# A change to a kernel

A Trainium2 kernel in raw Bass. Each change is traced through the code before it is run; then its result is given, and at the end why.

## The inputs

From the reference program:

~~~python
kernel_name = 'mk_conv_preact_d2_conv_nchw32_f63137'
_drawn_inputs = setup_inputs
def setup_inputs(seed: int = 0):
    np.random.seed(seed)
    _w = jnp.asarray
    def _rec_inputs():
        import jax
        import jax.numpy as jnp
        _gk = jax.random.key(seed)
        x = 7.22e-05 + 1 * jax.random.normal(jax.random.fold_in(_gk, 1), (4, 32, 256, 256), jnp.float32)
        return x
    x = _rec_inputs()
    def _L0_conv_setup():
        import jax, jax.numpy as jnp
        import numpy as np
        PI = np.pi
        EPS_A = 0.0001
        def _frft_1d(x, a):
            a = jnp.clip(a, EPS_A, 2.0 - EPS_A)
            N = x.shape[-1]
            x = jnp.fft.ifftshift(x, axes=-1)
            alpha = a * PI / 2.0
            tan_a2 = jnp.tan(a * PI / 4.0)
            sin_a = jnp.sin(alpha)
            n = jnp.arange(N, dtype=jnp.float32) - N // 2
            c1 = jnp.exp(-1j * PI * n ** 2 * tan_a2 / N)
            c2 = jnp.exp(-1j * PI * n ** 2 / (N * sin_a))
            y = jnp.fft.ifft(jnp.fft.fft(x * c1, axis=-1) * c2, axis=-1)
            y = y * c1 / jnp.sqrt(jnp.abs(sin_a) + 1e-12)
            return jnp.fft.fftshift(y, axes=-1)
        def _frft2d(x, ax, ay):
            y = _frft_1d(x, ay)
            y = jnp.swapaxes(_frft_1d(jnp.swapaxes(y, -1, -2), ax), -1, -2)
            return y
        key = jax.random.key(seed)
        kx, = jax.random.split(key, 1)
        B, C, H, W = (4, 32, 256, 256)
        x = jax.random.normal(kx, (B, C, H, W), dtype=jnp.float32)
        alpha = jnp.float32(0.5)
        w = jnp.zeros((C, 2 * C), dtype=jnp.float32)
        w = w.at[jnp.arange(C), jnp.arange(C)].set(1.0)
        return {'x': x, 'alpha': alpha, 'w': w}
    _L0_conv_all = _L0_conv_setup()
    _L0_conv_in = {k: v for k, v in _L0_conv_all.items() if k in ('alpha', 'w', )}
    del _L0_conv_all
    def _L1_conv_setup():
        import jax, jax.numpy as jnp
        import numpy as np
        key = jax.random.key(seed)
        k1, k2 = jax.random.split(key)
        x = jax.random.normal(k1, (8, 32, 252, 252), dtype=jnp.float32)
        weight = jax.random.normal(k2, (32, 32, 5, 5), dtype=jnp.float32)
        return {'x': x, 'weight': weight}
    _L1_conv_all = _L1_conv_setup()
    _L1_conv_in = {k: v for k, v in _L1_conv_all.items() if k in ('weight', )}
    del _L1_conv_all
    return {
        "x": x,
        "L0_conv_alpha": _L0_conv_in["alpha"],
        "L0_conv_w": _L0_conv_in["w"],
        "L1_conv_weight": _L1_conv_in["weight"],
    }
def setup_inputs(seed=0):
    import zlib
    import numpy as np
    out = dict(_drawn_inputs(seed))
    spreads = {}
    factors = {}
    for name, (base, spread) in spreads.items():
        noise = np.random.default_rng([zlib.crc32(name.encode()), seed]).standard_normal(out[name].shape)
        drawn = base * np.exp(spread * noise) if base else spread * noise
        out[name] = jnp.asarray(drawn.astype(out[name].dtype))
    for name, factor in factors.items():
        out[name] = (out[name] * factor).astype(out[name].dtype)
    return out
~~~

## The kernel

This version passes the check below. Parts that the changes do not touch are left out, as marked.

~~~python
from contextlib import ExitStack
import numpy as np
import concourse.bass as bass
from concourse import mybir
P = 128
F32 = mybir.dt.float32
F16 = mybir.dt.float16
I32 = mybir.dt.int32
ALU = mybir.AluOpType
ACT = mybir.ActivationFunctionType
AX_X = mybir.AxisListType.X
PI = float(np.float32(np.pi))
# ... lines 13 to 23 left out
def frft_conv_kernel(nc, x, alpha, grid_sq, dft_cos, dft_sin, mix_w, conv_w, tap, quad_mean, out, x1_dram):
    B, C, H, W = x.shape
    Q = P // C
    NPAIR = C // 2
    NB = H // P
    EW, OW = W // 2 + 1, W // 2 - 1
    NBLK = H // Q + 1
    NUNIT = NBLK // 2 + 1
    HALF = NUNIT // 2
    ROWS = (HALF * 2 * Q, HALF * 2 * Q + Q)
    RMAX = ROWS[1]
    EXT = H + 4
    WP = W + 4
# ... lines 37 to 41 left out
    CB = 5
    assert P == Q * C and NB == 2 and NBLK == 65 and NUNIT == 33 and NOUT == 2 * HALF
    with ExitStack() as ctx:
# ... lines 45 to 47 left out
        arena = sb("arena", [P, 8 * RMAX * C // 2])
        Zflat = arena[:, :].bitcast(F16).rearrange("p (l n) -> p l n", l=8)
        Z = arena[:, :].bitcast(F16).rearrange("p (t k r c) -> p t k r c", t=2, k=4, c=C)
        dft = arena[:, 0:1024].rearrange("p (s k m) -> p s k m", s=2, k=2)
        kern = arena[:, 1024:3072].rearrange("p (s k n) -> p s k n", s=2, k=2)
        part_tmp = arena[:, 3072:6144].rearrange("p (i n) -> p i n", n=256)
        parts = arena[:, 6144:7680].rearrange("p (j n) -> p j n", j=3)
        g_sum = arena[:, 7680:8192]
        grid = arena[:, 8192:8712].rearrange("p (i n) -> p i n", i=2)
# ... lines 57 to 67 left out
        raw = sb("raw", [P, 2, 2, NB, W])
        fold = sb("fold", [P, 2, 2, 2, NB, P])
        split = sb("split", [P, 4, 2, 2, 2, NB, P], F16)
        res = sb("res", [P, 4, 2, W])
        trf = sb("trf", [P, 4, 2, 2, W])
        odd = sb("odd", [P, 2, 2, 2 * OW])
        sq = sb("sq", [P, 2, 2, 2, W])
        convw_raw = sq[:, :].rearrange("p a b c w -> p (a b c w)")[:, 0:3 * KT * P]\
            .rearrange("p (s k m) -> p s k m", s=3, k=KT)
        mag = sb("mag", [P, 4, 2, W])
# ... lines 78 to 83 stand in the diff
        sc = sb("sc", [P, 16])
        bst1 = sb("bst1", [P, C, 6])
        mv1 = sb("mv1", [P, NPAIR, 2])
        gn1 = sb("gn1", [P, 6, NPAIR])
        bst2 = sb("bst2", [P, NBLK, 6])
        gn2 = sb("gn2", [P, 16])
        wmax = sb("wmax", [P, 3])
        names = """primed consts_in first_in0 first_in1 parts_done gcol_hi gcol_lo gcol_ready setup_p setup_v setup_a setup_mm g_ready mid_in link raw_in0 raw_in1 norm_own norm_done raw_n raw_hi raw_lo
# ... lines 92 to 98 stand in the diff
        x1_out = [S[f"x1_out{i}"] for i in range(4)]
        st_in = [S["st_in0"], S["st_in1"]]
        first_in = [S["first_in0"], S["first_in1"]]
        cv_out = [S["cv_out0"], S["cv_out1"]]
# ... lines 103 to 109 left out
        PRIME = {"raw_n": 2, "raw_lo": 2, "s1_free": 4, "y_free": 2, "cv_free": 2, "cv_part": 2, "cv_out0": 64, "cv_out1": 64,
                 "st1_done": 2, "xc_lo": 1, "w_ready": 1, "x1_out0": 16, "x1_out1": 16, "x1_out2": 16, "x1_out3": 16}
        def wait(eng, name, n):
            eng.wait_ge(S[name], n + PRIME.get(name, 0))
# ... lines 114 to 116 left out
        def walk(eng, step, n, start, ahead):
            for u, pair in ((0, Pair(0, 0, 0, 0)), (1, Pair(1, 1, 0, 0)), (2, None)):
                start(u)
                step(u, u, pair)
            with eng.Fori(0, 3) as i:
# ... lines 122 to 127 left out
        class Half:
            def __init__(self, b, h, conv, stats):
                self.b, self.h, self.conv, self.stats = b, h, conv, stats
                self.n = HALF + h
                self.first = b * NUNIT + HALF * h
                self.pairs = (b * 2 + h) * NPAIR
                self.chans = (b * 2 + h) * C
                self.rows = ROWS[h]
            def has(self, v):
# ... lines 137 to 146 stand in the diff
                    return None
                return p
        def batches(eng, half, last_conv):
            def batch(b, conv, stats):
                half(Half(b, 0, conv, stats))
                half(Half(b, 1, conv, stats))
            batch(0, False, True)
            with eng.Fori(1, B - 1) as b:
                batch(b, True, True)
            batch(B - 1, True, False)
            last_conv()
        def after(hf):
            if hf.h == 0:
                return Half(hf.b, 1, hf.conv, hf.stats)
            return Half(hf.b + 1, 0, True, True) if hf.stats else None
        GCOL = ((0, 0, EW), (3 * EW, 1, OW))
        def gcol_part(j):
            base, first, n = GCOL[j]
            part = parts[:, j, :].rearrange("p (i n) -> p i n", i=2)[:, :, first:first + n]
            return (part, *(Gcol[:, t, base + n:base + 3 * n].rearrange("p (i n) -> p i n", i=2) for t in range(2)))
# ... lines 167 to 173 left out
        def _(sp):
            sp.dma_start(grid[:, 0, :], grid_sq).then_inc(S["consts_in"], 16)
            sp.dma_start(sc[:, 0:1], alpha.to_broadcast([P, 1])).then_inc(S["consts_in"], 16)
            sp.dma_start(dft[:, 0, :, :], dft_cos.rearrange("(k p) m -> p k m", p=P)).then_inc(S["consts_in"], 16)
            sp.dma_start(dft[:, 1, :, :], dft_sin.rearrange("(k p) m -> p k m", p=P)).then_inc(S["consts_in"], 16)
            sp.dma_start(mixw[:, :, :], mix_w).then_inc(S["consts_in"], 16)
            sp.dma_start(tapm[:, :, :], tap).then_inc(S["consts_in"], 16)
            sp.dma_start(quadm[:, :], quad_mean).then_inc(S["consts_in"], 16)
            sp.dma_start(convw_raw[:, 0:2], conv_w).then_inc(S["w_in"], 16)
            def load_stats(b, p):
                wait(sp, "st1_done", b * C + 2 * p)
                for k in range(2):
                    sp.dma_start(stat_in[:, k, :], x_stat[bass.ds(b, 1), :, bass.ds(2 * p + k, 1), :]
                                 .rearrange("b p c n -> (b p) (c n)")).then_inc(st_in[k], 16)
            def load_raw(hf, g, k, free=False):
                if not free:
                    wait(sp, "raw_n", hf.pairs + g - 1)
                sp.dma_start(raw[:, k, :, :, :], x_rows[bass.ds(hf.b, 1), :, bass.ds(2 * g, 2), :, :]
                             .rearrange("b p c k w -> (b p) c k w")).then_inc(raw_in[k], 16)
            sp.wait_ge(S["primed"], 1)
            for g in range(C // 4):
                if g >= 2:
                    wait(sp, "st1_done", 4 * (g - 1))
                sp.dma_start(four_channels(g % 2), x_stat[0, :, 4 * g:4 * g + 4, :]).then_inc(first_in[g % 2], 16)
            sp.wait_ge(S["g_ready"], 2)
            sp.wait_ge(S["setup_p"], 1)
            for r, (t, im) in enumerate(((0, 0), (0, 0), (1, 0), (0, 1), (0, 1), (1, 1))):
                first = neg_mid[0:1, t, :] if im else Grow[0:1, t, 1, 0, 1:1 + EW]
                second = Grow[0:1, t, 1, 0 if im else 1, 1:1 + EW]
                sp.dma_start(Gmid[r:r + 1, 0:EW], first).then_inc(S["mid_in"], 16)
                sp.dma_start(Gmid[r:r + 1, EW:2 * EW], second).then_inc(S["mid_in"], 16)
            def load_res(hf, u, s):
                b, h = hf.b, hf.h
                per = 9 if s == 0 else 8
                wait(sp, f"x1_out{s}", b * (16 * per) + 64 * h + 4 * (u - s))
                for q in range(Q):
                    row = 8 * u + (q - 1 + 8 * HALF * h)
                    if isinstance(u, int) and u == 0 and h == 0 and q == 0:
                        rows = x[bass.ds(b, 1), :, 1:4:2, :]
                    elif isinstance(u, int) and u == HALF:
                        r = [H - 1, H - 2, H - 3, 2][q]
                        rows = x[bass.ds(b, 1), :, r:r + 1, :]
                    else:
# ... lines 217 to 226 stand in the diff
                    sp.dma_start(out[bass.ds(cb, 1), :, bass.ds(16 * c + (4 * k + q), 2, step=8), :]
                                 .rearrange("b c r w -> (b c) r w"), outs[C * q:C * q + C, k, :, :])\
                      .then_inc(cv_out[k], 16)
            def load_weights(cb):
                sp.wait_ge(S["u_done"], (cb + 1) * NUNIT)
                sp.dma_start(convw_raw[:, 0:2], conv_w).then_inc(S["w_in"], 16)
            def start_conv(cb):
                for s in range(4):
                    wait(sp, f"x1_out{s}", (cb + 1) * (16 * (9 if s == 0 else 8)))
                load_chunk(cb, 0)
# ... lines 237 to 242 left out
            def half(hf):
                b = hf.b
                if hf.h == 0 and hf.conv:
                    load_weights(b - 1)
                with sp.Fori(0, NPAIR // 2 - 2) as i:
                    for k in range(2):
                        load_raw(hf, 2 * i + (k + 4), k)
                if hf.h == 0 and hf.conv:
                    start_conv(b - 1)
                load_res(hf, 0, 0)
                sp.wait_ge(S["s1_free"], hf.chans + C + 4)
                for r, (t, ri) in enumerate(((0, 0), (1, 0), (0, 0), (0, 1), (1, 1), (0, 1))):
# ... lines 255 to 261 stand in the diff
                        load_stats(b + 1, u - 3)
                    if hf.has(u - 1) and not (isinstance(u, int) and u == 1):
                        load_res(hf, u - 1, (s + 3) % 4)
                    if hf.has(u - 3):
                        v, t, m = u - 3, (s + 1) % 4, hf.blocks(u - 3)
# ... lines 267 to 287 stand in the diff
            for k in range(4):
                ahead(Half(0, 0, False, True), k)
            batches(sp, half, last)
        @block.gpsimd
        def _(pool):
# ... lines 293 to 298 left out
            for j in range(2):
                part, hi, lo = gcol_part(j)
                ins = nc.gpsimd.tensor_tensor(lo, part, hi, ALU.subtract)
            ins.then_inc(S["gcol_lo"], 1)
            def pair_lo(hf, g, k):
                pool.wait_ge(S["raw_hi"], hf.pairs + g + 1)
                nc.gpsimd.tensor_tensor(split[:, k, 1], fold[:, k % 2], split[:, k, 0], ALU.subtract)\
                    .then_inc(S["raw_lo"], 1)
# ... lines 307 to 322 stand in the diff
                with pool.Fori(0, NPAIR // 4 - 1) as i:
                    for k in range(4):
# ... lines 325 to 330 stand in the diff
                        n = hf.blocks(u)
                        pool.wait_ge(S["sq_done"], hf.first + u + 1)
                        nc.gpsimd.tensor_tensor(sq[:, s % 2, 0, 0:n], sq[:, s % 2, 0, 0:n], sq[:, s % 2, 1, 0:n], ALU.add)\
# ... lines 334 to 337 left out
                        nc.gpsimd.tensor_tensor(ang[:, t, 0:m], trf[:, t, 0:m, 0, :], sq[:, t % 2, 0, 0:m], ALU.mult)\
                            .then_inc(S["u_done"], 1)
                    if hf.has(u):
# ... lines 341 to 356 stand in the diff
        @block.scalar
        def _(act):
            A = nc.scalar
            act.wait_ge(S["setup_v"], 1)
            A.activation(grid[:, 0, :], grid[:, 1, :], ACT.Sin).then_inc(S["setup_a"], 1)
            act.wait_ge(S["setup_v"], 2)
            A.activation(grid[:, 1, :], grid[:, 1, :], ACT.Sin).then_inc(S["setup_a"], 1)
            act.wait_ge(S["parts_done"], 1)
            for j in range(2):
                part, hi, lo = gcol_part(j)
                ins = A.copy(hi, part)
            ins.then_inc(S["gcol_hi"], 1)
            act.wait_ge(S["gcol_lo"], 1)
            for j in range(2):
                _, hi, lo = gcol_part(j)
                for im, to in zip((hi[:, 1, :], lo[:, 1, :]), minus_im(j)):
                    ins = A.activation(to, im, ACT.Copy, scale=-1.0)
            ins.then_inc(S["gcol_ready"], 1)
            def root_of_variance1(b):
                act.wait_ge(S["st1_v"], b * 3 + 3)
                A.activation(gn1[:, 3, :], gn1[:, 1, :], ACT.Sqrt).then_inc(S["st1_a"], 1)
            def root_of_variance2(cb):
                act.wait_ge(S["gn2_v"], cb * 4 + 3)
                A.activation(gn2[:, 5:6], gn2[:, 4:5], ACT.Sqrt).then_inc(S["gn2_a"], 1)
            def pair_hi(hf, g, k):
                wait(act, "raw_n", hf.pairs + g + 1)
                A.copy(split[:, k, 0], fold[:, k % 2]).then_inc(S["raw_hi"], 1)
            def normalise(hf, g, k):
                act.wait_ge(S["link1"], (hf.b + 1) * LINKS1)
# ... lines 386 to 394 stand in the diff
                A.activation(outs[:, k, :, :], psum[:, 5 + 2 * k, :].rearrange("p (j w) -> p j w", j=2),
                             ACT.Identity, bias=gn2[:, 8:9], scale=gn2[:, 9:10]).then_inc(S["cv_part"], 1)
            def ahead(hf, k):
# ... lines 398 to 405 left out
            def half(hf):
                def product_hi(c, s):
                    act.wait_ge(S["s1_mm"], hf.chans + c + 1)
                    A.activation(Z[:, 0, :, 0:hf.rows, bass.ds(c, 1)].rearrange("p k r c -> p k (r c)"),
                                 rows_of(s, hf.rows), ACT.Copy, scale=1.0 / G_SCALE).then_inc(S["z_hi"], 1)
                def pair(g, k):
# ... lines 412 to 414 left out
                    if not isinstance(g, int) or g + AHEAD + 1 < NPAIR:
# ... lines 416 to 418 left out
                turns = 1 if hf.h == 0 and hf.conv else 0
                for k in range(4 * turns):
                    pair(k, k)
                if turns:
                    root_of_variance2(hf.b - 1)
                with act.Fori(turns, NPAIR // 4 - 1) as i:
                    for k in range(4):
                        pair(4 * i + k, k)
                pair(NPAIR - 4, 0)
                if hf.h == 0 and hf.conv:
                    chunk_hi(hf.b - 1, 0, 0)
                for c in range(C - 2 * AHEAD, C):
                    product_hi(c, c % 4)
                def angle(u, s):
                    if hf.has(u - 2):
                        v, t, m = u - 2, (s + 2) % 4, hf.blocks(u - 2)
                        act.wait_ge(S["u_done"], hf.first + v + 1)
                        A.activation(ang[:, t, 0:m], ang[:, t, 0:m], ACT.Arctan).then_inc(S["at_done"], 1)
                        A.activation(trf[:, t, 0:m, 1, :], trf[:, t, 0:m, 1, :], ACT.Sign).then_inc(S["sgn_done"], 1)
                def roots(u, s):
                    if hf.has(u):
                        n = hf.blocks(u)
                        wait(act, "y_free", hf.first + u + 1)
                        A.activation(sq[:, s % 2, 0, 0:n], trf[:, s, 0:n, 0, :], ACT.Square)
                        A.activation(sq[:, s % 2, 1, 0:n], trf[:, s, 0:n, 1, :], ACT.Square).then_inc(S["sq_done"], 1)
                        act.wait_ge(S["sum_done"], hf.first + u + 1)
# ... lines 445 to 450 stand in the diff
                        k = 2 * (s % 2)
                        A.copy(odd[:, s % 2, 0:n, :], psum[:, k:k + n, 2 * EW:512])
                        A.copy(trf[:, s, 0:n, :, 0:EW:EW - 1], psum[:, k:k + n, 0:2 * EW]
# ... lines 454 to 464 stand in the diff
                walk(act, step, hf.n, start, lambda k: ahead(after(hf), k))
            def last():
                root_of_variance2(B - 1)
# ... lines 468 to 477 stand in the diff
            for k in range(4):
                ahead(Half(0, 0, False, True), k)
            batches(act, half, last)
        @block.vector
        def _(dve):
# ... lines 483 to 518 left out
            link(V.tensor_scalar(sc[:, 6:7], acc[:, 0:1], float(W), None, ALU.mult))
# ... lines 520 to 526 left out
            link(V.tensor_scalar(th[:, 0:2], th[:, 0:2], sc[:, 5:6], 1.0 / W, ALU.mult, ALU.mult))
            link(V.tensor_scalar(th[:, 4:260], th[:, 4:260], sc[:, 5:6], 1.0 / W, ALU.mult, ALU.mult))
            link(V.tensor_scalar(th[:, 2:4], th[:, 2:4], sc[:, 7:8], None, ALU.mult))
            link(V.tensor_scalar(kk, th, float(1 / (2 * np.pi)), ROUND, ALU.mult, ALU.add))
            link(V.tensor_scalar(kk, kk, ROUND, None, ALU.subtract))
            for part in (TWO_PI_A, TWO_PI_B, TWO_PI_C):
                link(V.scalar_tensor_tensor(th, kk, -part, th, ALU.mult, ALU.add))
# ... lines 534 to 546 left out
            link(V.tensor_scalar(sc[:, 12:14], cos_[:, 0:2], G_SCALE / W, None, ALU.mult))
            link(V.tensor_scalar(sc[:, 14:16], sin_[:, 0:2], G_SCALE / W, None, ALU.mult))
# ... lines 549 to 557 left out
            for j, (t0, t1, ur, ui, gr, gi) in enumerate(work):
# ... lines 559 to 561 left out
            for j, (t0, t1, ur, ui, gr, gi) in enumerate(work):
                V.scalar_tensor_tensor(ur, psum[:, j, 256:512], sc[:, 14 + j // 2:15 + j // 2], t0, ALU.mult, ALU.add)
                ins = V.scalar_tensor_tensor(ui, psum[:, j, 256:512], sc[:, 12 + j // 2:13 + j // 2], t1,
                                             ALU.mult, ALU.subtract)
# ... lines 566 to 572 left out
            for t0, t1, ur, ui, gr, gi in work:
                V.tensor_tensor(gr, gr, t1, ALU.add)
                ins = V.tensor_tensor(gi, gi, t0, ALU.subtract)
# ... lines 576 to 582 left out
            for j in range(2):
                ins = V.tensor_tensor(Grow[:, 1, j, :, 1:1 + H], rows[j], Grow[:, 0, j, :, 1:1 + H], ALU.subtract)
# ... lines 585 to 591 left out
            def pair_stats(b, p):
                for k in range(2):
                    dve.wait_ge(st_in[k], (b - 1) * (16 * NPAIR) + 16 * p + 16)
                    V.bn_stats(bst1[:, bass.ds(2 * p + k, 1), :].rearrange("p c s -> p (c s)"), stat_in[:, k, :])\
# ... lines 596 to 606 left out
            def mean1(b):
                dve.wait_ge(S["st1_p"], b * 2 + 1)
                link1(V.tensor_copy(gn1[:, 0:2, :], sums1.rearrange("p (g s) -> p s g", s=2)), b, 1)
                link1(V.tensor_tensor(w0, mv1[:, :, 0], mean, ALU.subtract), b, 2)
# ... lines 611 to 632 left out
            def fold_pair(hf, g, k):
                dve.wait_ge(S["link1"], (hf.b + 1) * LINKS1)
                dve.wait_ge(raw_in[k], (hf.pairs + g) * 8 + (16 - 8 * k))
                V.tensor_scalar(raw[:, k, 0], raw[:, k, 0], gn1[:, 4, bass.ds(g, 1)], gn1[:, 5, bass.ds(g, 1)],
                                ALU.mult, ALU.add).then_inc(S["norm_own"], 1)
                wait(dve, "raw_lo", hf.pairs + g - 1)
                for c in range(2):
                    dve.wait_ge(S["norm_done" if c else "norm_own"], hf.pairs + g + 1)
                    a = raw[:, k, c]
                    V.tensor_tensor(fold[:, k, 0, c, :, 1:P], a[:, :, 1:P], a[:, :, W - 1:P:-1], ALU.add)
                    V.tensor_tensor(fold[:, k, 1, c, :, 1:P], a[:, :, 1:P], a[:, :, W - 1:P:-1], ALU.subtract)
                a = raw[:, k].rearrange("p c k w -> p (c k) w")
                e = fold[:, k].rearrange("p f c k w -> p f (c k) w")
                V.tensor_copy(e[:, :, :, 0].rearrange("p f n -> p n f"), a[:, :, 0:P + 1:P]).then_inc(S["raw_n"], 1)
# ... lines 647 to 661 stand in the diff
                    wait(dve, "cv_part", cb * NOUT + 2 * c + (k + 1))
                    V.scalar_tensor_tensor(outs[:, k], psum[:, 6, :].rearrange("p (j w) -> p j w", j=2), gn2[:, 9:10],
                                           outs[:, k], ALU.mult, ALU.add).then_inc(S["cv_free"], 1)
            def spread2(b):
                dve.wait_ge(S["st2_done"], (b + 1) * NBLK)
                link2(V.tensor_copy(bst2[0:C, 0, :], bst2[0:C, NBLK - 1, :]), b, 1)
                V.memset(gn2[:, 4:8], 0.0)
                V.bn_aggr(gn2[:, 0:2], bst2[:, 0:NBLK - 1, :].rearrange("p j s -> p (j s)")).then_inc(S["gn2_v"], 1)
            def mean2(b):
                dve.wait_ge(S["gn2_p"], b * 3 + 1)
                link2(V.tensor_copy(gn2[:, 2:4], sums2[:, 0:2]), b, 2)
                link2(V.tensor_tensor(gn2[:, 6:7], gn2[:, 0:1], gn2[:, 2:3], ALU.subtract), b, 3)
                V.tensor_tensor(gn2[:, 7:8], gn2[:, 6:7], gn2[:, 6:7], ALU.mult).then_inc(S["gn2_v"], 1)
            def var2(b):
                dve.wait_ge(S["gn2_p"], b * 3 + 2)
                dve.wait_ge(S["gn2_v"], b * 4 + 2)
                V.scalar_tensor_tensor(gn2[:, 4:5], sums2[:, 2:3], EPS, gn2[:, 3:4], ALU.add, ALU.add)\
                    .then_inc(S["gn2_v"], 1)
            def scale2(b):
                dve.wait_ge(S["gn2_a"], b + 1)
                dve.wait_ge(S["gn2_v"], b * 4 + 3)
                link2(V.reciprocal(gn2[:, 6:7], gn2[:, 5:6]), b, 4)
                link2(V.tensor_tensor(gn2[:, 6:7], gn2[:, 6:7], gn2[:, 4:5], ALU.mult), b, 5)
                link2(V.tensor_tensor(gn2[:, 6:7], gn2[:, 6:7], gn2[:, 5:6], ALU.add), b, 6)
                link2(V.tensor_scalar(gn2[:, 10:11], gn2[:, 6:7], 0.5, None, ALU.mult), b, 7)
                V.tensor_tensor(wmax[:, 1:2], wmax[:, 0:1], gn2[:, 10:11], ALU.add).then_inc(S["gn2_v"], 1)
                link2(V.reciprocal(gn2[:, 7:8], gn2[:, 10:11]), b, 8)
                link2(V.tensor_scalar(gn2[:, 11:12], gn2[:, 7:8], X_SCALE, None, ALU.mult), b, 9)
                link2(V.scalar_tensor_tensor(gn2[:, 12:13], gn2[:, 2:3], -1.0, gn2[:, 11:12], ALU.mult, ALU.mult), b, 10)
                dve.wait_ge(S["w_in"], (b + 2) * 16)
                V.scalar_tensor_tensor(convw_raw[:, 0:2, 3, :], tapm[:, :, :], gn2[:, 10:11], convw_raw[:, 0:2, 3, :],
                                       ALU.mult, ALU.add).then_inc(S["link2"], 1)
            def factor2(b):
                dve.wait_ge(S["gn2_p"], b * 3 + 3)
                link2(V.tensor_scalar(gn2[:, 13:14].bitcast(I32), sums2[:, 3:4].bitcast(I32), 0x7F800000, None,
                                      ALU.bitwise_and), b, 12)
                V.tensor_copy(gn2[:, 8:9], gn2[:, 2:3])
                V.tensor_scalar(gn2[:, 9:10], gn2[:, 13:14], 1.0 / (W_SCALE * X_SCALE), None, ALU.mult)
                link2(V.reciprocal(gn2[:, 14:15], gn2[:, 13:14]), b, 13)
                link2(V.tensor_tensor(convw_raw[:, 2], convw_raw[:, 0], convw_raw[:, 1], ALU.add), b, 14)
                V.tensor_scalar(gn2[:, 14:15], gn2[:, 14:15], W_SCALE, None, ALU.mult).then_inc(S["link2"], 1)
            def weights(b):
                dve.wait_ge(S["link2"], (b + 1) * LINKS2)
                V.tensor_scalar(convw[:, 0], convw_raw[:, :, :, :], gn2[:, 14:15], None, ALU.mult)\
                    .then_inc(S["w_ready"], 1)
                wait(dve, "w_ready", b * 2 + 1)
                V.scalar_tensor_tensor(convw[:, 1], convw_raw[:, :, :, :], gn2[:, 14:15], convw[:, 0],
                                       ALU.mult, ALU.subtract).then_inc(S["w_ready"], 1)
            def half(hf):
                b = hf.b
                def product_lo(c, s):
                    dve.wait_ge(S["z_hi"], hf.chans + c + 1)
                    V.scalar_tensor_tensor(Z[:, 1, :, 0:hf.rows, bass.ds(c, 1)].rearrange("p k r c -> p k (r c)"),
                                           rows_of(s, hf.rows), 1.0 / G_SCALE,
                                           Z[:, 0, :, 0:hf.rows, bass.ds(c, 1)].rearrange("p k r c -> p k (r c)"),
                                           ALU.mult, ALU.subtract).then_inc(S["s1_free"], 1)
                def pair(g, k):
# ... lines 719 to 721 left out
                parts = {1: mean2, 3: var2, 4: scale2, 5: factor2} if hf.h == 0 and hf.conv else {}
# ... lines 723 to 725 left out
                for g in range(peeled):
                    pair(g, g)
                    if g in parts:
                        parts[g](b - 1)
                with dve.Fori(0, (NPAIR - AHEAD - peeled) // 2) as i:
                    for k in range(2):
                        pair(2 * i + (k + peeled), k + peeled)
                if parts:
                    normalise_x1(b - 1, 0)
                    weights(b - 1)
# ... lines 736 to 741 stand in the diff
                        ev = psum[:, k:k + n, 0:2 * EW].rearrange("p j (i w) -> p j i w", i=2)[:, :, :, 1:EW - 1]
                        od = odd[:, s % 2, 0:n, :].rearrange("p j (i w) -> p j i w", i=2)
                        V.tensor_tensor(trf[:, s, 0:n, :, 1:EW - 1], ev, od, ALU.add)
                        V.tensor_tensor(trf[:, s, 0:n, :, W - 1:EW - 1:-1], ev, od, ALU.subtract).then_inc(S["y_free"], 1)
# ... lines 746 to 750 left out
                    if hf.has(u - 2):
                        v, t, m = u - 2, (s + 2) % 4, hf.blocks(u - 2)
                        dve.wait_ge(S["sgn_done"], hf.first + v + 1)
                        V.scalar_tensor_tensor(ang[:, t, 0:m], ang[:, t, 0:m], float(np.pi / 4), trf[:, t, 0:m, 1, :],
                                               ALU.subtract, ALU.mult).then_inc(S["ang_done"], 1)
                    if hf.has(u - 3):
# ... lines 757 to 759 left out
                        if isinstance(v, int):
# ... lines 761 to 764 left out
                                        res[:, t, 0:m, :], ALU.add).then_inc(S["x1_done"], 1)
                        dve.wait_ge(S["x1_done"], hf.first + v + 1)
                        for e in range(m):
                            V.bn_stats(bst2[:, bass.ds(2 * v + (e + 2 * HALF * hf.h), 1), :].rearrange("p c s -> p (c s)"),
# ... lines 769 to 779 stand in the diff
                walk(dve, step, hf.n, start, lambda k: ahead(after(hf), k))
            def last():
                for part in (spread2, mean2, var2, scale2, factor2):
# ... lines 783 to 792 stand in the diff
        @block.tensor
        def _(pe):
            T = nc.tensor
# ... lines 796 to 809 left out
            def sum2(cb, n):
                pe.wait_ge(S["gn2_v"], cb * 4 + (1, 2, 4)[n])
                to, by, of = ((sums2[:, 0:2], quadm, gn2[:, 0:2]), (sums2[:, 2:3], quadm, gn2[:, 7:8]),
                              (sums2[:, 3:4], ones, wmax[:, 1:2]))[n]
                T.matmul(to, by[:, :], of, start=True, stop=True).then_inc(S["gn2_p"], 1)
            def sum2_read(cb, n):
                name, value = (("link2", cb * LINKS2 + 2), ("gn2_v", cb * 4 + 3), ("link2", cb * LINKS2 + 12))[n]
                pe.wait_ge(S[name], value)
            def conv_part(cb, chunk, k, j):
                wait(pe, "w_ready", cb * 2 + 2)
                wait(pe, "xc_lo", cb * HALF + chunk + 1)
                passes = [(kx, xt, wt) for kx in range(KT) for xt, wt in ((0, 0), (1, 0), (0, 1))]
                cut = len(passes) // 2
                for n, mine in ((0, passes), (1, passes[:cut])) if j == 0 else ((1, passes[cut:]), (2, passes)):
                    if n == 0:
                        wait(pe, "cv_part", cb * NOUT + 2 * chunk - 1)
                    if n == 1 and j == 0:
                        wait(pe, "cv_free", cb * NOUT + 2 * chunk)
                    if n == 2:
                        wait(pe, "cv_part", cb * NOUT + 2 * chunk)
                    blocks = (slice(0, 6, 5), slice(1, 4, 2), slice(2, 5, 2))[n]
                    for kx, xt, wt in mine:
                        ins = T.matmul(psum[:, 5 + n, :], convw[:, wt, (0, 2, 1)[n], kx, :],
                                       conv_in[:, k, xt, blocks, 4 - kx:4 - kx + W],
                                       start=(kx, xt, wt) == passes[0], stop=(kx, xt, wt) == passes[-1])
                    if n != 1 or j == 1:
                        ins.then_inc(S["cv_mm"], 1)
            def half(hf):
                b, R = hf.b, hf.rows
                first_row = ROWS[0] * hf.h
                def channel(c, k, e, sums=None):
                    s = (2 * k + e) % 4
                    wait(pe, "s1_free", hf.chans + c - 3)
                    first = not isinstance(hf.first, int) or hf.first > 0
                    if first and s == 0:
                        wait(pe, "y_free", hf.first)
                    if first and s == 2:
                        pe.wait_ge(S["x1_done"], hf.first)
                    if s >= 2 and hf.conv:
                        wait(pe, "cv_free", (b - 1) * NOUT + HALF * hf.h)
                    if sums is not None:
                        sum2(b - 1, sums)
                    for f in range(2):
                        n = 0
                        if f == 1 and sums is not None:
                            sum2_read(b - 1, sums)
                        for kb in range(NB):
                            for xt, gt in ((0, 0), (0, 1), (1, 0)):
                                ins = T.matmul(psum[:, 2 * s + f, :].rearrange("p (i r) -> p i r", i=2)[:, :, 0:R],
                                               split[:, k, xt, f, e, kb, :],
# ... lines 860 to 863 left out
                def rows_pair(g, k, sums=None):
                    wait(pe, "raw_lo", hf.pairs + g + 1)
                    for e in range(2):
                        channel(2 * g + e, k, e, None if e else sums)
                turns = 2 if hf.h == 0 and hf.conv else 0
                for g in range(4 * turns):
                    rows_pair(g, g % 4, {3: 0, 5: 1, 7: 2}.get(g))
                with pe.Fori(turns, NPAIR // 4) as i:
                    for k in range(4):
                        rows_pair(4 * i + k, k)
                def transform(u, s, n):
                    if isinstance(u, int) and u == 0:
# ... lines 876 to 878 left out
                    wait(pe, "y_free", hf.first + u - 1)
                    for j in range(n):
                        cols = bass.ds((2 * u + j) * P, P)
# ... lines 882 to 893 left out
                def mix(u, s, n):
                    pe.wait_ge(S["ang_done"], hf.first + u + 1)
                    if not isinstance(hf.first + u, int) or hf.first + u > 0:
                        pe.wait_ge(S["x1_done"], hf.first + u)
                    dst = psum[:, 4, 0:256 * n]
                    T.matmul(dst, mixw[:, 0, :], mag[:, s, 0:n].rearrange("p j w -> p (j w)"), start=True, stop=False)
                    T.matmul(dst, mixw[:, 1, :], ang[:, s, 0:n].rearrange("p j w -> p (j w)"),
                             start=False, stop=True).then_inc(S["mix_mm"], 1)
# ... lines 902 to 913 stand in the diff
                walk(pe, step, hf.n, start, lambda k: None)
            def last():
                wait(pe, "cv_free", (B - 1) * NOUT)
                for n in range(3):
                    sum2(B - 1, n)
                with pe.Fori(0, HALF // 2) as i:
                    for k in range(2):
                        for j in range(2):
                            conv_part(B - 1, 2 * i + k, k, j)
# ... lines 923 to 925 left out
def kernel(**inputs):
# ... lines 927 to 930 left out
    B, C, H, W = x.shape
# ... lines 932 to 936 left out
    for q in range(Q):
        for part in range(2):
            mix_w[q * C:(q + 1) * C, part, q * C:(q + 1) * C] = w0[:, part * C:(part + 1) * C].T
# ... lines 940 to 950 left out
    n = np.arange(W)
    pos = np.minimum(n, W - n).astype(np.float64) ** 2
    frq = (n - W // 2).astype(np.float64) ** 2
    grid_sq = np.concatenate([pos.reshape(2, P).T, frq.reshape(2, P).T, np.tile(pos, (P, 1))], axis=1).astype(np.float32)
    turn = 2 * np.pi * (np.outer(n, n) % W) / W
# ... lines 956 to 963 left out
    args.append(nc.dram_tensor("x1_dram", (B, P, H // Q + 1, W), f32, kind="Internal").ap())
# ... lines 965 to 967 left out
~~~

## The check

Each version is built for the chip and then run in the instruction-level simulator with its race detector on. The run must end, and the outputs must be finite and agree with the reference within bounds. A version can fail by a data race, a semaphore race, a deadlock, NaN or inf, wrong values, a read of memory that it has not written, or a refusal by the build. The simulator fills memory that was never written with NaN and refuses most reads of bytes that still belong to an earlier tile. The race detector takes semaphore waits and drains, with what follows from them, as order. Queue order serves between TensorE's matmuls and transposes, except in the row-tile case below; on another engine it does not order a compute instruction's write after an earlier compute instruction's read, whatever the distance. It also counts as data races, when nothing orders them, two engines on one PSUM bank and 32-partition quadrant, reads included; two matmuls from different row tiles of one tiling mode into one bank and quadrant; and two Pool instructions in which different Q7 cores both read or both write the same 16 partitions, the cores being counted from each operand's start partition. A wait on an engine's compute instruction covers its earlier compute instructions. Most reads of SBUF or PSUM bytes last written under another tensor's name are refused, padding included.

## Change 1, to the kernel above

~~~diff
--- before.py
+++ after.py
@@ -78,6 +78,7 @@
         ang = sb("ang", [P, 4, 2, W])
         stat_in = sb("stat_in", [P, 2, 2 * W])
         x1t = sb("x1t", [P, CB + 1, WP])
+        x1t_more = arena[:, 0:(CB + 1) * WP].rearrange("p (j w) -> p j w", j=CB + 1)
         conv_in = sb("conv_in", [P, 2, 2, CB + 1, WP], F16)
         outs = sb("outs", [P, 2, 2, W])
         ang_s = sb("ang_s", [P, 3, 3])
@@ -92,7 +93,7 @@
             s1_mm s1_free z_hi zmid_in s2_mm y_free odd_done sq_done sum_done r_done d_done rec_done u_done at_done
             sgn_done ang_done mix_mm x1_done st2_done res_in0 res_in1 res_in2 res_in3 x1_out0 x1_out1 x1_out2 x1_out3
             st_in0 st_in1 st1_done st1_v st1_p st1_a gn2_v gn2_p gn2_a w_in w_ready link1 link2
-            xc_in xc_pad xc_n xc_extra xc_dif xc_hi xc_lo cv_mm cv_part cv_free cv_out0 cv_out1""".split()
+            xc_in xc_more_in xc_pad xc_n xc_extra xc_dif xc_hi xc_lo cv_mm cv_part cv_free cv_out0 cv_out1""".split()
         S = {n: ctx.enter_context(nc.semaphore(n)) for n in names}
         raw_in = [S["raw_in0"], S["raw_in1"]]
         res_in = [S[f"res_in{i}"] for i in range(4)]
@@ -137,10 +138,16 @@
                 return not isinstance(v, int) or 0 <= v < self.n
             def blocks(self, v):
                 return 1 if isinstance(v, int) and v == HALF else 2
-            def next_chunk(self, pair):
-                if pair is None or not self.conv or pair.j or (self.h and isinstance(pair.c, int) and pair.c == HALF // 2 - 1):
+            def next_chunk(self, pair, j):
+                if pair is None or not self.conv or pair.j != j or (self.h and isinstance(pair.c, int) and pair.c == HALF // 2 - 1):
                     return None
                 return pair.c + (HALF // 2 * self.h + 1)
+            def ended(self, u, pair):
+                if not self.conv:
+                    return None
+                if pair is not None and pair.j == 0 and not (isinstance(u, int) and u == 0):
+                    return pair.c + (HALF // 2 * self.h - 1)
+                return HALF // 2 * self.h + HALF // 2 - 1 if isinstance(u, int) and u == HALF + 2 else None
             def stat(self, u):
                 p = u - 3
                 if not self.stats or self.h or (isinstance(p, int) and not 0 <= p < HALF):
@@ -217,10 +224,10 @@
                         rows = x[bass.ds(b, 1), :, bass.ds(row, 2, step=4), :]
                     sp.dma_start(res[C * q:C * q + C, s, 0:hf.blocks(u), :], rows.rearrange("b c r w -> (b c) r w"))\
                       .then_inc(res_in[s], 16)
-            def load_chunk(cb, e):
-                wait(sp, "xc_lo", cb * HALF + e)
-                sp.dma_start(x1t[:, 0:CB, 1:1 + W], x1_dram[bass.ds(cb, 1), :, bass.ds(4 * e, CB), :]
-                             .rearrange("b p j w -> (b p) j w")).then_inc(S["xc_in"], 16)
+            def load_chunk(cb, e, buf=x1t, ring=1):
+                wait(sp, "xc_lo", cb * HALF + e + (1 - ring))
+                sp.dma_start(buf[:, 0:CB, 1:1 + W], x1_dram[bass.ds(cb, 1), :, bass.ds(4 * e, CB), :]
+                             .rearrange("b p j w -> (b p) j w")).then_inc(S["xc_in" if buf is x1t else "xc_more_in"], 16)
             def store_out(cb, c, k):
                 wait(sp, "cv_free", cb * NOUT + 2 * c + (k + 1))
                 for q in range(Q):
@@ -255,7 +262,7 @@
                     sp.dma_start(Zmid[r:r + 1, 0:hf.rows * C], Zflat[0:1, 4 * t + 2 + ri, 0:hf.rows * C])\
                       .then_inc(S["zmid_in"], 16)
                 def step(u, s, pair):
-                    e = hf.next_chunk(pair)
+                    e = hf.next_chunk(pair, 0)
                     if e is not None:
                         load_chunk(b - 1, e)
                     if hf.stat(u) is not None:
@@ -267,21 +274,25 @@
                         sp.wait_ge(S["x1_done"], hf.first + v + 1)
                         sp.dma_start(x1_dram[bass.ds(b, 1), :, bass.ds(2 * v + 2 * HALF * hf.h, m), :]
                                      .rearrange("b p j w -> (b p) j w"), res[:, t, 0:m, :]).then_inc(x1_out[t], 16)
-                    if pair is not None and hf.conv and pair.j:
+                    c = hf.ended(u, pair)
+                    if c is not None:
                         for k in range(2):
-                            store_out(b - 1, pair.c + HALF // 2 * hf.h, k)
+                            store_out(b - 1, c, k)
                     if isinstance(u, int) and u == 2 and after(hf):
                         pre(after(hf))
                 walk(sp, step, hf.n, lambda k: None, lambda k: ahead(after(hf), k))
             def last():
                 load_weights(B - 1)
                 start_conv(B - 1)
-                with sp.Fori(0, HALF - 1) as i:
-                    load_chunk(B - 1, i + 1)
+                load_chunk(B - 1, 1, x1t_more, 2)
+                with sp.Fori(0, HALF // 2 - 1) as i:
+                    for e, buf in enumerate((x1t, x1t_more)):
+                        load_chunk(B - 1, 2 * i + (e + 2), buf, 2)
+                        for k in range(2):
+                            store_out(B - 1, 2 * i + e, k)
+                for e in (HALF - 2, HALF - 1):
                     for k in range(2):
-                        store_out(B - 1, i, k)
-                for k in range(2):
-                    store_out(B - 1, HALF - 1, k)
+                        store_out(B - 1, e, k)
                 for k in range(2):
                     wait(sp, f"cv_out{k}", B * HALF * 64)
             pre(Half(0, 0, False, True))
@@ -307,16 +318,17 @@
             def ahead(hf, k):
                 if hf and k < 2:
                     pair_lo(hf, k, k)
-            def chunk_lo(cb, e, k):
+            def chunk_differences(cb, e, buf=x1t):
                 pool.wait_ge(S["xc_n"], cb * HALF + e + 1)
-                nc.gpsimd.tensor_tensor(x1t[:, 5, :], x1t[:, 2, :], x1t[:, 3, :], ALU.subtract)\
+                nc.gpsimd.tensor_tensor(buf[:, 5, :], buf[:, 2, :], buf[:, 3, :], ALU.subtract)\
                     .then_inc(S["xc_extra"], 1)
-                nc.gpsimd.tensor_tensor(x1t[:, 0, :], x1t[:, 0, :], x1t[:, 1, :], ALU.subtract)
+                nc.gpsimd.tensor_tensor(buf[:, 0, :], buf[:, 0, :], buf[:, 1, :], ALU.subtract)
                 pool.wait_ge(S["xc_extra"], cb * HALF + e + 1)
-                nc.gpsimd.tensor_tensor(x1t[:, 2:5:2, :], x1t[:, 2:5:2, :], x1t[:, 1:4:2, :], ALU.subtract)\
+                nc.gpsimd.tensor_tensor(buf[:, 2:5:2, :], buf[:, 2:5:2, :], buf[:, 1:4:2, :], ALU.subtract)\
                     .then_inc(S["xc_dif"], 1)
+            def chunk_lo(cb, e, k, buf=x1t):
                 pool.wait_ge(S["xc_hi"], cb * HALF + e + 1)
-                nc.gpsimd.tensor_tensor(conv_in[:, k, 1], x1t[:, :, :], conv_in[:, k, 0], ALU.subtract)\
+                nc.gpsimd.tensor_tensor(conv_in[:, k, 1], buf[:, :, :], conv_in[:, k, 0], ALU.subtract)\
                     .then_inc(S["xc_lo"], 1)
             def half(hf):
                 pair_lo(hf, 2, 2)
@@ -325,6 +337,7 @@
                         pair_lo(hf, 4 * i + (k + AHEAD), (k + AHEAD) % 4)
                 pair_lo(hf, NPAIR - 1, 3)
                 if hf.h == 0 and hf.conv:
+                    chunk_differences(hf.b - 1, 0)
                     chunk_lo(hf.b - 1, 0, 0)
                 def step(u, s, pair):
                     if hf.has(u):
@@ -341,16 +354,23 @@
                         pool.wait_ge(S["r_done"], hf.first + u + 1)
                         nc.gpsimd.tensor_tensor(sq[:, s % 2, 0, 0:n], sq[:, s % 2, 1, 0:n], mag[:, s, 0:n], ALU.add)\
                             .then_inc(S["d_done"], 1)
-                    e = hf.next_chunk(pair)
+                    e = hf.next_chunk(pair, 0)
+                    if e is not None:
+                        chunk_differences(hf.b - 1, e)
+                    e = hf.next_chunk(pair, 1)
                     if e is not None:
                         chunk_lo(hf.b - 1, e, 1 - pair.k)
                 walk(pool, step, hf.n, lambda k: None, lambda k: ahead(after(hf), k))
             def last():
+                chunk_differences(B - 1, 0)
                 chunk_lo(B - 1, 0, 0)
+                chunk_differences(B - 1, 1, x1t_more)
                 with pool.Fori(0, HALF // 2 - 1) as i:
-                    chunk_lo(B - 1, 2 * i + 1, 1)
-                    chunk_lo(B - 1, 2 * i + 2, 0)
-                chunk_lo(B - 1, HALF - 1, 1)
+                    chunk_lo(B - 1, 2 * i + 1, 1, x1t_more)
+                    chunk_differences(B - 1, 2 * i + 2, x1t)
+                    chunk_lo(B - 1, 2 * i + 2, 0, x1t)
+                    chunk_differences(B - 1, 2 * i + 3, x1t_more)
+                chunk_lo(B - 1, HALF - 1, 1, x1t_more)
             for k in range(4):
                 ahead(Half(0, 0, False, True), k)
             batches(pool, half, last)
@@ -386,9 +406,9 @@
                 act.wait_ge(raw_in[k], (hf.pairs + g) * 8 + (16 - 8 * k))
                 A.activation(raw[:, k, 1], raw[:, k, 1], ACT.Identity, bias=gn1[:, 5, bass.ds(g, 1)],
                              scale=gn1[:, 4, bass.ds(g, 1)]).then_inc(S["norm_done"], 1)
-            def chunk_hi(cb, e, k):
+            def chunk_hi(cb, e, k, buf=x1t):
                 act.wait_ge(S["xc_dif"], cb * HALF + e + 1)
-                A.copy(conv_in[:, k, 0], x1t[:, :, :]).then_inc(S["xc_hi"], 1)
+                A.copy(conv_in[:, k, 0], buf[:, :, :]).then_inc(S["xc_hi"], 1)
             def rows_out(cb, c, k):
                 act.wait_ge(S["cv_mm"], cb * (3 * HALF) + 3 * c + (2 * k + 1))
                 wait(act, f"cv_out{k}", cb * (HALF * 64) + c * 64)
@@ -445,6 +465,12 @@
                         A.activation(mag[:, s, 0:n], sq[:, s % 2, 0, 0:n], ACT.Sqrt, bias=tiny[:, 0:1])
                         A.activation(sq[:, s % 2, 1, 0:n], trf[:, s, 0:n, 1, :], ACT.Abs).then_inc(S["r_done"], 1)
                 def step(u, s, pair):
+                    c = hf.ended(u, pair)
+                    if c is not None:
+                        rows_out(hf.b - 1, c, 1)
+                    e = hf.next_chunk(pair, 1)
+                    if e is not None:
+                        chunk_hi(hf.b - 1, e, 1 - pair.k)
                     if hf.has(u):
                         n = hf.blocks(u)
                         act.wait_ge(S["s2_mm"], hf.first + u + 1)
@@ -454,11 +480,8 @@
                                .rearrange("p j (i w) -> p j i w", i=2)[:, :, :, 0:EW:EW - 1]).then_inc(S["odd_done"], 1)
                     angle(u, s)
                     roots(u, s)
-                    e = hf.next_chunk(pair)
-                    if e is not None:
-                        chunk_hi(hf.b - 1, e, 1 - pair.k)
-                    if pair is not None and hf.conv:
-                        rows_out(hf.b - 1, pair.c + HALF // 2 * hf.h, pair.j)
+                    if pair is not None and hf.conv and pair.j:
+                        rows_out(hf.b - 1, pair.c + HALF // 2 * hf.h, 0)
                 def start(k):
                     if k == 2 and hf.h == 1 and hf.stats:
                         root_of_variance1(hf.b + 1)
@@ -468,10 +491,10 @@
                 chunk_hi(B - 1, 0, 0)
                 with act.Fori(0, HALF // 2 - 1) as i:
                     for k in range(2):
-                        chunk_hi(B - 1, 2 * i + (k + 1), 1 - k)
+                        chunk_hi(B - 1, 2 * i + (k + 1), 1 - k, (x1t_more, x1t)[k])
                         for e in range(2):
                             rows_out(B - 1, 2 * i + k, e)
-                chunk_hi(B - 1, HALF - 1, 1)
+                chunk_hi(B - 1, HALF - 1, 1, x1t_more)
                 for k in range(4):
                     rows_out(B - 1, HALF - 2 + k // 2, k % 2)
             root_of_variance1(0)
@@ -647,15 +670,15 @@
             def ahead(hf, k):
                 if hf and k in (0, 1, 3):
                     fold_pair(hf, k - k // 3, (0, 1, None, 0)[k])
-            def normalise_x1(cb, e):
-                dve.wait_ge(S["xc_in"], (cb * HALF + e + 1) * 16)
-                V.tensor_scalar(x1t[:, 0:CB, 1:1 + W], x1t[:, 0:CB, 1:1 + W], gn2[:, 11:12], gn2[:, 12:13],
+            def normalise_x1(cb, e, buf=x1t, loads=None):
+                dve.wait_ge(S["xc_in" if buf is x1t else "xc_more_in"], (cb * HALF + e + 1 if loads is None else loads) * 16)
+                V.tensor_scalar(buf[:, 0:CB, 1:1 + W], buf[:, 0:CB, 1:1 + W], gn2[:, 11:12], gn2[:, 12:13],
                                 ALU.mult, ALU.add).then_inc(S["xc_pad"], 1)
                 dve.wait_ge(S["xc_pad"], cb * HALF + e + 1)
-                V.tensor_copy(x1t[:, 0:CB, 0:1], x1t[:, 0:CB, 2:3])
-                V.tensor_copy(x1t[:, 0:CB, W + 1:W + 2], x1t[:, 0:CB, W - 1:W])
-                V.tensor_copy(x1t[:, 0:CB, W + 2:W + 3], x1t[:, 0:CB, W - 2:W - 1])
-                V.tensor_copy(x1t[:, 0:CB, W + 3:W + 4], x1t[:, 0:CB, 3:4]).then_inc(S["xc_n"], 1)
+                V.tensor_copy(buf[:, 0:CB, 0:1], buf[:, 0:CB, 2:3])
+                V.tensor_copy(buf[:, 0:CB, W + 1:W + 2], buf[:, 0:CB, W - 1:W])
+                V.tensor_copy(buf[:, 0:CB, W + 2:W + 3], buf[:, 0:CB, W - 2:W - 1])
+                V.tensor_copy(buf[:, 0:CB, W + 3:W + 4], buf[:, 0:CB, 3:4]).then_inc(S["xc_n"], 1)
             def add_middle(cb, c):
                 dve.wait_ge(S["cv_mm"], cb * (3 * HALF) + 3 * c + 2)
                 for k in range(2):
@@ -736,6 +759,9 @@
                 for c in range(C - 2 * AHEAD, C):
                     product_lo(c, c % 4)
                 def step(u, s, pair):
+                    c = hf.ended(u, pair)
+                    if c is not None:
+                        add_middle(b - 1, c)
                     if hf.has(u):
                         n, k = hf.blocks(u), 2 * (s % 2)
                         dve.wait_ge(S["odd_done"], hf.first + u + 1)
@@ -769,11 +795,9 @@
                                        res[:, t, e, :]).then_inc(S["st2_done"], 1)
                     if hf.stat(u) is not None:
                         pair_stats(b + 1, u - 3)
-                    e = hf.next_chunk(pair)
+                    e = hf.next_chunk(pair, 0)
                     if e is not None:
                         normalise_x1(b - 1, e)
-                    if pair is not None and hf.conv and pair.j:
-                        add_middle(b - 1, pair.c + HALF // 2 * hf.h)
                 def start(k):
                     if hf.h == 1 and hf.stats:
                         (spread1, mean1, scale1)[k](b + 1)
@@ -783,10 +807,13 @@
                     part(B - 1)
                 normalise_x1(B - 1, 0)
                 weights(B - 1)
-                with dve.Fori(0, HALF - 1) as c:
-                    normalise_x1(B - 1, c + 1)
+                normalise_x1(B - 1, 1, x1t_more, 1)
+                with dve.Fori(0, HALF // 2 - 1) as i:
+                    for e, buf, loads in ((0, x1t, (B - 1) * HALF + i + 2), (1, x1t_more, i + 2)):
+                        normalise_x1(B - 1, 2 * i + (e + 2), buf, loads)
+                        add_middle(B - 1, 2 * i + e)
+                for c in (HALF - 2, HALF - 1):
                     add_middle(B - 1, c)
-                add_middle(B - 1, HALF - 1)
             for k in range(4):
                 ahead(Half(0, 0, False, True), k)
             batches(dve, half, last)
@@ -902,12 +929,18 @@
                 def step(u, s, pair):
                     if isinstance(u, int) and u == 0:
                         wait(pe, "s1_free", hf.chans + C)
-                    if pair is not None and hf.conv:
-                        conv_part(b - 1, pair.c + HALF // 2 * hf.h, pair.k, pair.j)
+                    def part():
+                        if pair is not None and hf.conv:
+                            conv_part(b - 1, pair.c + HALF // 2 * hf.h, pair.k, pair.j)
+                    early = isinstance(u, int) and u == 0
+                    if early:
+                        part()
                     if hf.has(u):
                         transform(u, s, hf.blocks(u))
                     if hf.has(u - 3):
                         mix(u - 3, (s + 1) % 4, hf.blocks(u - 3))
+                    if not early:
+                        part()
                 def start(k):
                     if k and hf.h == 1 and hf.stats:
                         sum1(b + 1, k - 1)
~~~

### Trace

1. Hunks in order.
 - x1t_more is a view of arena, 6*260 = 1560 fp32 columns.
 - Semaphore xc_more_in is new.
 - next_chunk takes j, and ended(u, pair) is new.
 - load_chunk takes buf and ring.
 - SP: stores move to the ended step, and last() alternates two buffers.
 - Pool: chunk_lo splits into chunk_differences (j=0) and chunk_lo (j=1).
 - ACT: chunk_hi moves to the start of the j=1 step, rows_out(c,0) to its end, and rows_out(c,1) to the ended step.
 - DVE: normalise_x1 takes buf and loads, and add_middle moves to the ended step.
 - PE: conv_part (banks 5-7) moves behind transform and mix, except at u=0.

2. Constants: HALF=16, NOUT=32, eight chunks per half. Printed pairs are c=0 at u=0 (j=0) and u=1 (j=1), then None at u=2. The placement in the loop and tail of walk is left out. Three loop trips of four slots plus a tail give c=1 at u=3,4 and c=6 at u=13,14, then c=7 near u=16,17. `ended` gives c-1 at each j=0 step except u=0, and chunk 7+8h at u=18. Both halves reach u=18, since v=u-3 must reach 15 (h=0) or 16 (h=1). Each chunk ends exactly once.

3. Is conv_in overwritten while PE still reads it? chunk_hi(c+1) runs at the start of c's j=1 step and writes conv_in[1-k], whose last reader is chunk c-1. ACT ran rows_out(c-1,1) one step earlier, with cv_mm at cb*48+3(c-1)+3, the last matmul of that chunk. For chunk 9 at u=1 of half 1 the reader is chunk 7, covered at u=18. Chunk 0 of the next batch replaces 14, also covered. Pool's write of the low half follows xc_hi, hence the same order.

4. PSUM banks 5, 6, 7. PE's n=0 waits `cb * NOUT + 2 * chunk - 1` on cv_part, which is rows_out(c-1,0) having read bank 5. n=1 waits cv_free 2c, both parts of add_middle(c-1). n=2 waits cv_part 2c, rows_out(c-1,1) on bank 7. In the next half, channel with s>=2 waits cv_free, and add_middle itself waits cv_part, so ACT's bank 7 read is included. Banks 0-4 of transform and mix are disjoint from the half-open bank 6 group.

5. Can the delays form a cycle? Take step u, j=0 of c. PE's conv_part(c) needs add_middle(c-1) at the start of DVE's step u. That needs rows_out(c-1,1) at the start of ACT's step u, which needs conv_part(c-1, j=1) at the end of PE's step u-1. PE's step u-1 needs mix(u-4), whose ang_done comes from DVE step u-2, and an older y_free. The chain always goes back. xc_lo(c) comes from Pool's step u-1, fed by ACT chunk_hi at the start of u-1, Pool differences in u-2, DVE normalise in u-2 and the SP load in u-2. DVE's step u-2 needs mix(u-5), which PE now issues before its conv_part of that step. No wait points forward.

6. Does u=0 block? PE runs part() first. For chunk 8 it needs xc_lo(8), made in half 0 at c=7, and cv_free for chunk 7, made at DVE u=18. Both precede. PE then reaches transform(0) and start(1), so mean1 on DVE gets its sums.

7. Output slots: rows_out(c,0) at the end of the j=1 step waits cv_out0 at 64c plus prime 64, i.e. store of c-1. SP issues that in its step j=0, behind `sp.wait_ge(S["x1_done"], hf.first + v + 1)` for v=u-3, which needs PE's mix(u-3), now ahead of conv_part. Chunk 8's rows_out at u=1 needs store 7 at SP's u=18, reached before half 1 begins.

8. last(), loads. x1t loads before it: 3*16=48. start_conv makes 49. In the loop i=0 waits (48+2)*16 for chunk 2, i=6 waits 56 for chunk 14. xc_more_in: chunk 1 waits 1, i=0 waits 2 for chunk 3, i=6 waits 8 for chunk 15; loads of 1,3..15 number eight. Ring 2: load e waits xc_lo at cb*16+e-1, plus prime 1, so chunk e-2 in the same buffer is finished. Only one load per semaphore is in flight, which suits the Trainium skill's DMA page: two DMAs sharing one semaphore can fill each other's count.

9. last(), progress. SP: load 0, load 1, load 2 (after lo 0), store 0, load 3 (after lo 1), store 1. DVE: norm 0, norm 1, norm 2, mid 0, norm 3, mid 1. Pool: dif 0, lo 0, dif 1, lo 1, dif 2, lo 2, dif 3. ACT: hi 0, hi 1, rows 0, hi 2, rows 1. Lo 1 needs hi 1, which needs dif 1 only. Norm 3 needs load 3, after store 0, after mid 0, which is earlier on DVE. The final trip i=6 gives norm 14, mid 12, norm 15, mid 13; lo 13, dif 14, lo 14, dif 15, then lo 15. All counts end at 16.

10. Is arena free and written when x1t_more is loaded? start_conv waits all four x1_out for (cb+1)*..., and SP saw x1_done of the last unit. That result follows mix, thus every transform reading Z, and the ACT and DVE writes to Z before it. The last half has no `after`, so nothing refills Z. Reads of x1t_more: columns 1..256 by DMA, 0 and 257..259 by the four copies, row 5 by Pool in full. The underlying name is arena throughout, as with dft and kern. fp32 Pool and DVE operands are in SBUF at 4-byte starts, and no space is added.

11. Own-engine order in Pool: the third subtract overwrites row 2 after xc_extra. The next write of row 5 in a buffer follows its chunk_lo through xc_lo, the load, xc_n. DVE's factor2 rewrites gn2[:, 8:10] after add_middle(15) saw cv_part, and after its own link2 waits. weights() rewrites convw after the same cv_mm evidence.

12. Forecast: no fault follows from the printed lines. The riskiest new access is the load of chunk 1 into arena, closed by the x1_out waits in start_conv; next is the early chunk_hi, closed by rows_out(c-1,1). The hidden tail of walk is the remaining doubt. The version should pass.

Verdict before the run: it passes the check (chance of passing: 87 in 100).

### Result

The version passed the check.

## Why change 1 passed

A near version failed with a semaphore race:

~~~text
SemaphoreRace: DVE (I-11785) waits for semaphore $162 xc_in >= 784, which can be met by SP (I-3520) (incremented it to 784) and also by SP (I-3522) (incremented it to 800): on hardware the wait may pass after either.
~~~

From that version to this one:

~~~diff
--- before.py
+++ after.py
@@ -94,5 +94,5 @@
             sgn_done ang_done mix_mm x1_done st2_done res_in0 res_in1 res_in2 res_in3 x1_out0 x1_out1 x1_out2 x1_out3
             st_in0 st_in1 st1_done st1_v st1_p st1_a gn2_v gn2_p gn2_a w_in w_ready link1 link2
-            xc_in xc_pad xc_n xc_extra xc_dif xc_hi xc_lo cv_mm cv_part cv_free cv_out0 cv_out1""".split()
+            xc_in xc_more_in xc_pad xc_n xc_extra xc_dif xc_hi xc_lo cv_mm cv_part cv_free cv_out0 cv_out1""".split()
         S = {n: ctx.enter_context(nc.semaphore(n)) for n in names}
         raw_in = [S["raw_in0"], S["raw_in1"]]
@@ -228,5 +228,5 @@
                 wait(sp, "xc_lo", cb * HALF + e + (1 - ring))
                 sp.dma_start(buf[:, 0:CB, 1:1 + W], x1_dram[bass.ds(cb, 1), :, bass.ds(4 * e, CB), :]
-                             .rearrange("b p j w -> (b p) j w")).then_inc(S["xc_in"], 16)
+                             .rearrange("b p j w -> (b p) j w")).then_inc(S["xc_in" if buf is x1t else "xc_more_in"], 16)
             def store_out(cb, c, k):
                 wait(sp, "cv_free", cb * NOUT + 2 * c + (k + 1))
@@ -671,6 +671,6 @@
                 if hf and k in (0, 1, 3):
                     fold_pair(hf, k - k // 3, (0, 1, None, 0)[k])
-            def normalise_x1(cb, e, buf=x1t):
-                dve.wait_ge(S["xc_in"], (cb * HALF + e + 1) * 16)
+            def normalise_x1(cb, e, buf=x1t, loads=None):
+                dve.wait_ge(S["xc_in" if buf is x1t else "xc_more_in"], (cb * HALF + e + 1 if loads is None else loads) * 16)
                 V.tensor_scalar(buf[:, 0:CB, 1:1 + W], buf[:, 0:CB, 1:1 + W], gn2[:, 11:12], gn2[:, 12:13],
                                 ALU.mult, ALU.add).then_inc(S["xc_pad"], 1)
@@ -808,8 +808,8 @@
                 normalise_x1(B - 1, 0)
                 weights(B - 1)
-                normalise_x1(B - 1, 1, x1t_more)
+                normalise_x1(B - 1, 1, x1t_more, 1)
                 with dve.Fori(0, HALF // 2 - 1) as i:
-                    for e, buf in enumerate((x1t, x1t_more)):
-                        normalise_x1(B - 1, 2 * i + (e + 2), buf)
+                    for e, buf, loads in ((0, x1t, (B - 1) * HALF + i + 2), (1, x1t_more, i + 2)):
+                        normalise_x1(B - 1, 2 * i + (e + 2), buf, loads)
                         add_middle(B - 1, 2 * i + e)
                 for c in (HALF - 2, HALF - 1):
~~~

The riskiest place is `last()`, where two loads of x1 rows can now be in flight. With `ring` 2, `load_chunk(B - 1, 1, x1t_more, 2)` waits for `xc_lo` at 48 plus the prime of 1, a value already reached when `start_conv` issues load 0.

In the near version both loads raised `xc_in`. Load 0 brings it to 49*16 = 784 and load 1 to 50*16 = 800. The message names a DVE wait for 784 that either SP increment can meet. That is likely `normalise_x1(B - 1, 0)`, whose wait is (3*16 + 0 + 1)*16 = 784.

The rule comes from the message and from the Trainium skill's page on DMA: engines finish independently, so a later load's partial increments can fill an earlier load's count.

This version uses `S["xc_in" if buf is x1t else "xc_more_in"]`. Load 2, the next on `xc_in`, waits for `xc_lo` 49 plus 1. Chunk 0's low half is then done, hence its normalise and the wait for 784. The `loads` argument matches: `xc_in` waits run from 50*16 to 56*16 in the loop and `xc_more_in` from 2*16 to 8*16, after a first wait of 16. Before, ring 1 protected the shared count, since each load waited until the previous chunk was finished.

The trace in hindsight. The forecast was right. Step 8 decided it: it recounted the loads on both semaphores, derived the ring-2 wait and named the shared-count hazard that the near run then showed. One closing phrase is false, in step 9: "All counts end at 16". Sixteen chunks pass in the last batch, but they make 8 loads on each load semaphore, 32 increments of `cv_free` and of `cv_part`, and 48 of `cv_mm`; the deadlock argument does not use the phrase. Step 2 placed chunks at slots from a loop body of `walk` that is left out, and steps 3, 5, 6 and 7 partly rest on that placement. The pass settles the doubt about the tail of `walk` for the checker; no chip run is shown.

To carry over. When a change lets a second DMA start before the first one's data has been awaited, check that the two raise different semaphores wherever a wait counts only the first, and recount each semaphore's waits from its own number of loads.
